# A change to a kernel

A Trainium2 kernel in raw Bass. Each change is traced through the code before it is run; then its result is given, and at the end why.

## The inputs

From the reference program:

~~~python
kernel_name = 'mk_cond_resid_d4_seqx_r8_2f5918'
~~~

The reference program's inputs, by name, type and shape:

~~~text
x: float32 [32, 32, 256]
itok_Bx257_0_4111: int32 [32, 257]
itok_B_37_3939: int32 [32]
itok_B_1_198: int32 [32]
itok_B_0_7: int32 [32]
fside_8xS_0: float32 [8, 32]
L0_cond_Wq: float32 [256, 256]
L0_cond_Wk: float32 [128, 256]
L0_cond_Wv: float32 [128, 256]
L0_cond_Wo: float32 [256, 256]
L0_cond_q_norm_scale: float32 [32]
L0_cond_k_norm_scale: float32 [32]
L0_cond_k_blocks: float32 [4112, 4, 16, 32]
L0_cond_v_blocks: float32 [4112, 4, 16, 32]
L1_cond_weights: float32 [200, 32, 32]
L2_cond_weights: float32 [8, 32, 32]
L3_cond_Wg: float32 [256, 1024]
L3_cond_Wu: float32 [256, 1024]
L3_cond_Wd: float32 [1024, 256]
L3_cond_Ag: float32 [8, 256, 16]
L3_cond_Bg: float32 [8, 16, 1024]
L3_cond_Au: float32 [8, 256, 16]
L3_cond_Bu: float32 [8, 16, 1024]
L3_cond_Ad: float32 [8, 1024, 16]
L3_cond_Bd: float32 [8, 16, 256]
~~~

## The kernel

This version passes the check below. Parts that the changes do not touch are left out, as marked.

~~~python
from contextlib import ExitStack
import concourse.bass as bass
import numpy as np
from concourse import mybir
F32 = mybir.dt.float32
F16 = mybir.dt.float16
F32R = mybir.dt.float32r
I32 = mybir.dt.int32
ALU = mybir.AluOpType
ACT = mybir.ActivationFunctionType
AX = mybir.AxisListType
P = 128
B, T, D = 32, 32, 256
H, G, HD = 8, 4, 32
GS = H // G
HALF = HD // 2
BLOCK, WINDOW = 16, 128
NBLK = 257
CACHE_BLOCKS = 16 * NBLK
GB = P // T
NG = B // GB
NPAIR = NG // 2
KD = D // P
SPAN = WINDOW + T
OLD = 9
SLOTS = 11
WIDTH = SLOTS * BLOCK
BT = 8
NT = B // BT
# ... lines 30 to 33 left out
NW = B * WS
# ... lines 35 to 41 left out
NF = FF // P
NR = 128
# ... lines 44 to 52 left out
def layout(fields):
    at, where = 0, {}
# ... lines 55 to 64 left out
def tables():
# ... lines 66 to 80 left out
    half = np.arange(HALF, dtype=np.float32) / np.float32(HALF)
# ... lines 82 to 97 left out
    put(c, C32, "group", s == (g % NG) * GB + g // NG)
    j, o = np.arange(WIDTH)[None, :] // BLOCK, np.arange(WIDTH)[None, :] % BLOCK
    put(c, C32, "own", (np.minimum(j, OLD - 1) * BT + s % BT) * BLOCK + o + TILE_AT[s // BT % 2])
# ... lines 101 to 107 stand in the diff
     ("wo", 0), "gate4", ("mix", 0), "up4", "gate5", "up5", ("kt", 1),
# ... lines 109 to 130 stand in the diff
VK_BANKS = (1, 2, 3, 4)
Q_BANKS = (5, 6, 1, 2)
QT_BANKS = (3, 4, 5, 6)
MIX_BANKS = ((1, 1), (0, 2))
SMALL = {"slots": (0, 0, NT), "writer": (0, 4, 8), "later": (0, 8, 24), "pos": (7, 0, NG), "lens": (7, 32, 64), "subj": (0, 64, 96),
         "scale": (0, 96, 224), "rows": (0, 224, 224 + WIDTH), "place": (0, 400, 400 + B + NG), "bias": (0, 440, 448),
         "qscale": (0, 448, 512)}
def build(nc, x, table, lens, cond, subj, side, Wq, Wk, Wv, Wo, qs, ks, kb, vb, w1, w2,
          Wg, Wu, Wd, Ag, Bg, Au, Bu, Ad, Bd, c128, c96, c32, out):
    ctx = ExitStack()
    with ctx:
        def sb(name, shape, dt=F32):
            return ctx.enter_context(nc.sbuf_tensor(name, shape, dt))
# ... lines 144 to 154 left out
        table_rows = nc.dram_tensor("table_rows", (2 * TILE_ROWS + NEW_ROWS, KV), F32, kind="Internal").ap()
        mix_rows = nc.dram_tensor("mix_rows", (2, B, T * T), F32, kind="Internal").ap()
        k128 = sb("k128", [P, C128_N])
# ... lines 158 to 164 stand in the diff
            return k96[:, C96[name][0]:C96[name][1]]
        def c3(name):
            return k32[:, C32[name][0]:C32[name][1]]
        ident = c1("ident")
        (gu_raw,), (gu_low,) = share([("gu_raw", [P, 2 * KD, FF], F32)], [("gu_low", [P, 2 * KD, FF], F32R)])
# ... lines 170 to 179 left out
        (mix_raw,), (first_t,), (d_high,) = share(
            [("mix_raw", [B, 2, T * T], F32)], [("first_t", [P, NG, P], F32)], [("d_high", [P, NF * D], F32R)])
        (wq_raw, wk_raw, wv_raw, w_vkq), (b_high,) = share(
            [("wq_raw", [P, 2, D], F32), ("wk_raw", [P, D], F32), ("wv_raw", [P, D], F32),
             ("w_vkq", [P, KD, 512], F32)],
            [("b_high", [NR, 2 * FF], F32R)])
        (wo_raw,), (ad_high,) = share([("wo_raw", [P, 2, GS, G * HD], F32)], [("ad_high", [P, NF * NR], F32R)])
        a_high = sb("a_high", [P, 2 * KD * NR], F32R)
        bd_high = sb("bd_high", [NR, D], F32R)
        w_o = sb("w_o", [P, GS, D])
# ... lines 190 to 222 left out
        adapt = sb("adapt", [NR, B])
# ... lines 224 to 252 left out
        alive = sb("alive", [NW, BLOCK], F16)
        blk_diag = sb("blk_diag", [B, SLOTS, B])
        later_same = sb("later_same", [NW, NW], F16)
        same = sb("same", [NW, SLOTS, NT, BT], F16)
        moved_by = sb("moved_by", [B, WIDTH])
        rows = sb("rows", [B, WIDTH])
# ... lines 259 to 263 left out
        bias = sb("bias", [P, NG])
        R = range(2)
# ... lines 266 to 270 left out
        mask = (sb("mask0", [P, GB, SPAN]), mask1)
        prob = (sb("prob0", [P, GB, 2, SPAN]), prob1)
        p_near = (sb("p_near0", [P, 2 * P]), p_near1)
        prob_near = (sb("prob_near0", [P, 2, GB, T]), prob_near1)
        o_t = (sb("o_t0", [P, GS, GB, T]), o_t1)
        def twin(n):
            return int(n == 1)
        top = [sb(f"top{r}", [P, GB * 2]) for r in R]
        ntop = [sb(f"ntop{r}", [P, GB * 2]) for r in R]
        den = [sb(f"den{r}", [P, GB * 2]) for r in R]
        rden = [sb(f"rden{r}", [P, GB * 2]) for r in R]
# ... lines 282 to 304 left out
        psum = ctx.enter_context(nc.psum_tensor("bank", [P, 8, 512], F32))
        bank = [psum[:, n, :] for n in range(8)]
# ... lines 307 to 316 left out
        wq_in = sem("wq_in")
        wo_in = sem("wo_in")
# ... lines 319 to 330 left out
        k_out = [sem(f"k_out{t}") for t in range(NT)]
        v_out = [sem(f"v_out{t}") for t in range(NT)]
# ... lines 333 to 335 left out
        w_psum = sem("w_psum")
        w_ready = sem("w_ready")
        arg_ready = sem("arg_ready")
        sin_ready = sem("sin_ready")
# ... lines 340 to 343 left out
        k_used = sem("k_used")
# ... lines 345 to 358 left out
        alive_ready = sem("alive_ready")
        bdiag_ready = sem("bdiag_ready")
        brow_psum = sem("brow_psum")
        same_ready = sem("same_ready")
        rows_psum = sem("rows_psum")
# ... lines 364 to 366 left out
        mix_in = sem("mix_in")
        mix_eye = sem("mix_eye")
# ... lines 369 to 377 left out
        firstt_ready = sem("firstt_ready")
        mixer_psum = sem("mixer_psum")
        mixer_ready = sem("mixer_ready")
# ... lines 381 to 384 left out
        top_ready = sem("top_ready")
        ntop_ready = sem("ntop_ready")
        exp_ready = sem("exp_ready")
        rden_ready = sem("rden_ready")
        prob_ready = sem("prob_ready")
# ... lines 390 to 397 left out
        x1_ready = sem("x1_ready")
        mix_psum = sem("mix_psum")
        x3_ready = sem("x3_ready")
# ... lines 401 to 422 left out
        def over(ap, axis, n):
            ap = ap.unsqueeze(axis)
            shape = list(ap.shape)
            shape[axis] = n
            return ap.broadcast_to(shape)
# ... lines 428 to 433 left out
        def small(name, rows=P):
            at = SMALL[name]
# ... lines 436 to 443 left out
        def _(sp):
            sp.dma_start(len_i[:, 0:1], lens.rearrange("(b o) -> b o", o=1)).then_inc(lens_in, 16)
            sp.dma_start(k96[:, :], c96).then_inc(k96_in, 16)
            sp.dma_start(k128[:, 0:C128["hide"][0]], c128[:, 0:C128["hide"][0]]).then_inc(k128_in, 16)
            sp.dma_start(wk_raw[:, :], Wk).then_inc(wvk_in, 16)
            sp.dma_start(wv_raw[:, :], Wv).then_inc(wvk_in, 16)
# ... lines 450 to 460 stand in the diff
                    for g in range(G):
                        lo = int(TILE_AT[t % 2])
                        sp.dma_start(table_rows[lo:lo + TILE_ROWS, at + g * HD:at + (g + 1) * HD].rearrange(
                            "(p o) d -> p o d", o=BLOCK),
                            raw[:, g * BLOCK * HD:(g + 1) * BLOCK * HD].rearrange("p (o d) -> p o d", d=HD)
                        ).then_inc(out_sem[t], 16)
            def new_rows(half):
                sp.wait_ge(v_ready, 2 * half + 2)
                sp.wait_ge(k_ready, half + 1)
# ... lines 470 to 472 left out
            def mix_blocks():
                sp.wait_ge(mix_out, 32)
                for n, block in enumerate((first_bd, second_bd)):
                    for s in range(GB):
                        sp.dma_start(block[s * T:(s + 1) * T, :, s * T:(s + 1) * T],
                                     mix_rows[n, :, :].rearrange("(g s) (c d) -> s c g d", s=GB, d=T)[s]
                                     ).then_inc(mix_back, 16)
            def gate_up(name, src, a, c):
                sp.dma_start(gu_raw[:, a * KD:(a + 1) * KD, c], src.rearrange("(k p) f -> p k f", p=P)[:, :, c]
                             ).then_inc(w_in[name], 16)
# ... lines 483 to 488 stand in the diff
            for a, src in enumerate((Ag, Au)):
                for k in range(KD):
                    at = (a * KD + k) * NR
                    sp.dma_start(a_raw[:, at:at + NR].rearrange("p (n r) -> p n r", r=RANK),
                                 src[:, k * P:(k + 1) * P, :].rearrange("n p r -> p n r")).then_inc(w_in["a"], 16)
            gate_up("g0", Wg, 0, lower)
            sp.wait_ge(zero_set, 2)
            mix_blocks()
            for a, src in enumerate((Bg, Bu)):
# ... lines 498 to 504 stand in the diff
            for half in range(2):
                sp.dma_start(d_raw[:, half * half_d:(half + 1) * half_d].rearrange("p (k d) -> p k d", k=NF // 2),
                             Wd[half * FF // 2:(half + 1) * FF // 2, :].rearrange("(k p) f -> p k f", p=P)
                             ).then_inc(w_in[f"d{half}"], 16)
            sp.wait_ge(ssum_ready, SUMS)
# ... lines 510 to 512 left out
            sp.dma_start(bd_raw[:, :], Bd.rearrange("n r f -> (n r) f")).then_inc(w_in["bd"], 16)
            for t in range(2, NT):
                for r in R:
                    sp.wait_ge(kv_in[r], 16 * (GB + 1) * 2)
                scatter_rows(t)
            def store(m):
                for r in R:
                    sp.wait_ge(y_ready, 2 * m + r + 1)
# ... lines 521 to 525 left out
            sp.wait_ge(y_out, 16 * NG)
        LOADS = {name: {"a": 2 * KD, "ad": NF}.get(name, 1) for name in SPLITS}
        @block.gpsimd
        def _(pool):
            pool.memset(ones[:, :], 1.0).then_inc(ones_set, 1)
            pool.memset(first_bd[:, :, :], 0.0).then_inc(zero_set, 1)
            pool.memset(second_bd[:, :, :], 0.0).then_inc(zero_set, 1)
            def load_blocks(t):
                for dst, src, seen, done in ((k_raw, kb, k_out, k_in), (v_raw, vb, v_out, v_in)):
                    if t:
                        pool.wait_ge(seen[t - 1], 16 * G)
                    pool.indirect_dma_start(dst, None, src.rearrange("n g o d -> n (g o d)"),
                                            bass.IndirectOffsetOnAxis(ap=blk_i[0:BK, t:t + 1], axis=0)).then_inc(done, 16)
            pool.wait_ge(blk_ready, 1)
            load_blocks(0)
            pool.wait_ge(cond_in, 16)
            pool.wait_ge(subj_in, 16)
            for n, (w, i) in enumerate(((w1, cond_i), (w2, subj_i))):
                pool.indirect_dma_start(mix_raw[:, n, :], None, w.rearrange("n c d -> n (c d)"),
# ... lines 545 to 551 stand in the diff
                pool.wait_ge(k_out[t], 16 * G)
                pool.wait_ge(v_out[t], 16 * G)
                pool.wait_ge(new_out, 32)
# ... lines 555 to 564 left out
            def normalise(n, r):
                for half in range(2):
                    pool.wait_ge(rden_ready, 2 * n + half + 1)
                    s = slice(2 * half, 2 * half + 2)
                    v = prob[twin(n)][:, s, :, 0:P].rearrange("p s c i -> p (s c) i")
                    scale = rden[r][:, 4 * half:4 * half + 4]
                    pool.tensor_tensor(v, v, over(scale, 2, P), ALU.mult).then_inc(prob_ready, 1)
                    pool.tensor_tensor(prob_near[twin(n)][:, :, s, :].rearrange("p c s i -> p s c i"),
                                       prob[twin(n)][:, s, :, P:SPAN],
                                       over(scale.rearrange("p (s c) -> p s c", c=2), 3, T),
# ... lines 575 to 580 stand in the diff
                        load_blocks(step[1])
                    elif step[0] == "gather":
                        if m + 2 < NPAIR:
# ... lines 584 to 590 stand in the diff
        @block.scalar
        def _(act):
            act.dma_start(tab_i[:, :], table).then_inc(tab_in, 16)
# ... lines 594 to 597 left out
            act.dma_start(subj_i[:, :], subj.rearrange("(b o) -> b o", o=1)).then_inc(subj_in, 16)
            act.dma_start(cond_i[:, :], cond.rearrange("(b o) -> b o", o=1)).then_inc(cond_in, 16)
            def take_xt(half, k):
                act.wait_ge(xt_psum, 2 * half + k + 1)
# ... lines 602 to 608 stand in the diff
                for k in range(KD):
                    take_xt(half, k)
            act.wait_ge(arg_ready, 1)
            act.activation(trig[:, :, :, :].rearrange("p a g f -> p (a g f)"),
                           rest[:, :, :, :].rearrange("p a g f -> p (a g f)"), ACT.Sin).then_inc(sin_ready, 1)
            def take_vk(i):
# ... lines 615 to 619 left out
                act.copy(new_kv[:, 2 * i:2 * i + 2, KH:KV], src[:, :, 0:KH]).then_inc(v_ready, 1)
            def square_q(i):
                act.wait_ge(q_psum, i + 1)
                act.wait_ge(ssum_ready, i + 1)
                act.activation(sq[i % 2][:, :], bank[Q_BANKS[i]][:, :], ACT.Square).then_inc(sq_ready, 1)
            def root(at, lo, hi):
                act.wait_ge(meansq_ready, at)
                act.activation(rms[:, lo:hi], meansq[:, lo:hi], ACT.Sqrt).then_inc(rms_ready, 1)
            def take_qt(i):
                act.wait_ge(qt_psum, i + 1)
                src = bank[QT_BANKS[i]][:, :].rearrange("p (n s c) -> p (n s) c", n=2, s=GB)
                for c in range(2):
# ... lines 632 to 640 stand in the diff
                                bank[6][:, :].rearrange("p (k g h d) -> p k g h d", k=KD, g=G, h=GS)[:, :, :, h, :])
            last.then_inc(w_ready, 1)
# ... lines 643 to 657 stand in the diff
                    if n == 1:
# ... lines 659 to 666 stand in the diff
                            last = act.activation(v, v, ACT.Exp, bias=ntop[r][:, j:j + 1], scale=qscale[:, n, j:j + 1],
                                                  accum_out=den[r][:, j:j + 1])
                        last.then_inc(exp_ready, 1)
                elif stage == "pt0":
                    act.wait_ge(pfar_psum, 2 * n + 1)
                    act.copy(p_far[r][:, 0:2, :].rearrange("p s c -> p (s c)"), b[2][:, :]).then_inc(pfar0_ready, 1)
                elif stage == "pv":
                    act.wait_ge(o_psum, n + 1)
                    act.copy(o_t[twin(n)][:, :, :, :].rearrange("p h s t -> p s h t"), heads(b)).then_inc(o_ready, 1)
                elif stage == "mix":
                    act.wait_ge(mix_psum, n + 1)
                    act.wait_ge(bias_ready, 1)
                    act.activation(xs[:, n, :], b[2][:, 0:D], ACT.Identity, bias=bias[:, n:n + 1]).then_inc(x3_ready, 1)
# ... lines 680 to 683 left out
            def take_high(name):
                act.wait_ge(w_in[name], 16 * LOADS[name])
                act.copy(WEIGHTS[name][1], WEIGHTS[name][0]).then_inc(high_ready, 1)
            def h_high_part(m, f):
                act.wait_ge(hf_ready, NF * m + f + 1)
                act.copy(h_high[:, f, :], hf[f % 2][:, :]).then_inc(hhigh_ready, 1)
            def ffn(piece, m):
                if piece == "adapt":
                    act.wait_ge(lowraw_ready, m + 1)
                    act.copy(low_high[:, :], low_raw[:, :]).then_inc(lowhigh_ready, 1)
                if piece.startswith("up"):
                    f = int(piece[2:])
                    act.wait_ge(gu_psum, NF * m + f + 1)
                    act.activation(th[f % 3][:, :], FFN_BANKS[f % 3][:, 0:PAIR_TOK], ACT.Tanh,
                                   scale=0.5).then_inc(tanh_ready, 1)
# ... lines 699 to 701 left out
                    h_high_part(m, NF - 1)
                elif piece == "down_lora1":
# ... lines 704 to 710 stand in the diff
                    elif step[0] in ("split", "high"):
                        take_high(step[1])
                    elif step[0] == "prod":
                        act.wait_ge(mixer_psum, step[1] + 1)
                        act.copy(mixer[:, 4 * step[1]:4 * step[1] + 4, :].rearrange("p g c -> p (g c)"),
                                 bank[MIX_BANKS[step[1]][1]][:, :]).then_inc(mixer_ready, 1)
# ... lines 717 to 723 stand in the diff
            for piece in FFN_PIECES:
                ffn(piece, NPAIR - 1)
        @block.vector
        def _(dve):
# ... lines 728 to 741 left out
            dve.tensor_scalar(diag_len[:, :], c3("eye32"), len_f[:, 0:1], None, ALU.mult).then_inc(pos_ready, 1)
# ... lines 743 to 754 left out
            dve.tensor_copy(blk_i[:, :], small("slots", BP)).then_inc(blk_ready, 1)
            then(dve.tensor_copy(wblk_f[:, :], small("writer", NW)[:, 0:1]))
# ... lines 757 to 763 left out
            dve.scalar_tensor_tensor(later_same[:, :], wblk_rows, wblk_f[:, 0:1], c9("later"), ALU.is_equal, ALU.mult
                                     ).then_inc(later_ready, 1)
            dve.wait_ge(k128_in, 16)
            dve.tensor_scalar(thresh[:, :], small("lens"), -BIG, BIG * WINDOW, ALU.mult, ALU.add)
            then(dve.scalar_tensor_tensor(angle[:, :, :], over(small("pos"), 2, HALF), c1("tok"),
                                          over(c1("freq"), 1, NG), ALU.add, ALU.mult))
# ... lines 770 to 779 left out
            dve.tensor_scalar(r2[:, 1, :], r2[:, 1, :], -float(np.pi / 2), None, ALU.add).then_inc(arg_ready, 1)
# ... lines 781 to 783 left out
            dve.scalar_tensor_tensor(alive[:, :], later_writes, 0.0, written[:, :], ALU.is_equal, ALU.mult
                                     ).then_inc(alive_ready, 1)
# ... lines 786 to 791 left out
            dve.tensor_scalar(diag_subj[:, :], c3("eye32"), subj_f[:, 0:1], None, ALU.mult).then_inc(scale_ready, 1)
            dve.wait_ge(brow_psum, 1)
            dve.tensor_scalar(same[:, :, :, :].rearrange("w j t b -> w (j t b)"), blk_rows, wblk_f[:, 0:1], None,
                              ALU.is_equal).then_inc(same_ready, 1)
            def rope_table(n):
                for a, (dst, t) in enumerate(((rope_c, 1), (rope_s, 0))):
                    scale = small("scale")[:, a * 2 * HD:(a + 1) * 2 * HD].rearrange("p (n d) -> p n d", n=2)[:, n, :]
                    last = dve.tensor_tensor(dst[:, n, :, :].rearrange("p g (a f) -> p g a f", a=2),
                                             over(trig[:, t, :, :], 2, 2),
                                             over(scale.rearrange("p (a f) -> p a f", a=2), 1, NG), ALU.mult)
                then(last)
            dve.wait_ge(scale_psum, 1)
            dve.wait_ge(sin_ready, 1)
            dve.tensor_scalar(adapt[:, :], small("subj"), c1("adapter"), None, ALU.is_equal)
# ... lines 806 to 814 left out
            def k_products(i):
                dve.wait_ge(v_ready, i + 1)
                n = slice(2 * i % KHALF, 2 * i % KHALF + 2)
                products(by_head(k_sin[i // 2][:, n, :], G), by_head(k_cos[i // 2][:, n, :], G),
                         by_head(bank[VK_BANKS[i]][:, :].rearrange("p (t c) -> p t c", t=2)[:, :, KH:KV], G), 0,
                         slice(2 * i, 2 * i + 2), G).then_inc(k_used, 1)
# ... lines 821 to 828 left out
            def k_finish(j):
                lo, hi = 16 * j, 16 * (j + 1)
                sum_squares(j, 2 * j + 2, lo)
                mean_squares(j + 1, lo, hi)
                dve.wait_ge(k_used, 2 * j + 2)
                k3 = k_sin[j][:, :, :].rearrange("p t c -> p (t c)")
                then(dve.tensor_tensor(k3, k3, k_cos[j][:, :, :].rearrange("p t c -> p (t c)"), ALU.add))
                dve.wait_ge(rms_ready, j + 1)
                then(dve.reciprocal(rstd[:, lo:hi], rms[:, lo:hi]))
# ... lines 838 to 852 stand in the diff
            then(dve.scalar_tensor_tensor(moved_by[:, :], won, 0.0, moved_by[:, :], ALU.is_gt, ALU.mult))
            then(dve.tensor_tensor(rows[:, :], moved_by[:, :], own, ALU.add))
            width = WIDTH
            for k in (3, 2, 1, 0):
                width -= 1 << k
                last = dve.copy_predicated(rows[:, 0:width], over(bits[:, k], 1, width), rows[:, 1 << k:width + (1 << k)])
# ... lines 859 to 866 stand in the diff
                dve.wait_ge(q_psum, NPAIR)
                groups = slice(2 * i, 2 * i + 2)
                products(by_head(q_sin[:, groups, :], H), by_head(q_cos[:, groups, :], H),
                         by_head(bank[Q_BANKS[i]][:, :].rearrange("p (t c) -> p t c", t=2), H), 1, groups, H
# ... lines 871 to 902 left out
            def attention(stage, n, r, b, pair):
                first = isinstance(pair, int) and pair == 0
# ... lines 905 to 911 left out
                elif stage == "scores":
                    dve.wait_ge(mask_ready, n + 1)
                    for half in range(2):
                        dve.wait_ge(scores_psum, 2 * n + half + 1)
                        dve.nop(nofuse=True)
                        for j in range(4 * half, 4 * half + 4):
                            s = (j // 2) % 2
                            last = dve.tensor_tensor_reduce(
                                prob[twin(n)][:, j // 2, j % 2, :], b[(2, 0)[half] + j % 2][:, s * SPAN:(s + 1) * SPAN],
                                mask[twin(n)][:, j // 2, :], 1.0, -3.0e38, ALU.add, ALU.max, top[r][:, j:j + 1])
                        last.then_inc(top_ready, 1)
                        dve.wait_ge(top_ready, 2 * n + half + 1)
# ... lines 924 to 929 stand in the diff
                        q = slice(4 * half, 4 * half + 4)
                        dve.reciprocal(rden[r][:, q], den[r][:, q]).then_inc(rden_ready, 1)
                elif stage == "pt1":
# ... lines 933 to 936 left out
                    dve.tensor_copy(p_near[twin(n)][:, :], b[0][:, 0:2 * P]).then_inc(pnear_ready, 1)
                elif stage == "wo":
                    dve.wait_ge(wo_psum, n + 1)
                    dve.tensor_tensor(xs[:, n, :], b[0][:, 0:D], xs[:, n, :], ALU.add).then_inc(x1_ready, 1)
# ... lines 941 to 948 left out
            def h_whole(m, f):
                b = FFN_BANKS[f % 3]
                at = NF * m + f + 1
                dve.wait_ge(tanh_ready, at)
                dve.scalar_tensor_tensor(gs[f % 2][:, :], th[f % 3][:, :], 1.0, b[:, 0:PAIR_TOK], ALU.add,
                                         ALU.mult).then_inc(gs_ready, 1)
                dve.wait_ge(gs_ready, at)
                dve.scalar_tensor_tensor(hf[f % 2][:, :], b[:, PAIR_TOK:], 0.5, gs[f % 2][:, :], ALU.mult,
                                         ALU.mult).then_inc(hf_ready, 1)
            def ffn(piece, m):
# ... lines 959 to 985 left out
                elif piece == "tail2":
                    for r in R:
                        dve.wait_ge(down_psum, 2 * m + r + 1)
                        dve.wait_ge(x3_ready, 2 * m + r + 1)
# ... lines 990 to 996 stand in the diff
                    elif step[0] == "mask":
                        if 2 * m + 2 + step[1] < NG:
                            make_mask(2 * m + 2 + step[1])
                    elif step[0] == "first":
                        dve.wait_ge(firstt_psum, step[1] + 1)
                        dve.tensor_copy(first_t[:, 4 * step[1]:4 * step[1] + 4, :].rearrange("p g c -> p (g c)"),
                                        bank[MIX_BANKS[step[1]][0]][:, :]).then_inc(firstt_ready, 1)
                    elif step[0] in ("split", "low"):
                        take_low(step[1])
                    elif step[0] in STAGES:
                        stage, r = step
                        attention(stage, 2 * m + 2 + r, r, HIGH_BANKS if first_pair and r else LOW_BANKS, pair)
            def take_low(name):
# ... lines 1010 to 1016 stand in the diff
            for piece in FFN_PIECES:
                ffn(piece, NPAIR - 1)
        @block.tensor
        def _(pe):
# ... lines 1021 to 1027 left out
            pe.matmul(small("slots", BP), own_blk[:, :, :].rearrange("s j b -> s (j b)"), c3("tile"), start=True, stop=True)
# ... lines 1029 to 1039 left out
            last.then_inc(w_psum, 1)
# ... lines 1041 to 1056 left out
            def project_vk(i):
                pe.wait_ge(xt_ready, 2 + 2 * (i // 2))
                project(i, VK_BANKS[i], slice(0, KV), vk_psum)
            def project_q(i):
                if i >= 2:
                    pe.wait_ge(k_used, i - 1)
                project(i, Q_BANKS[i], slice(KV, 512), q_psum)
            def turn_q(i):
                if i == 0:
                    pe.wait_ge(k_used, 4)
                pe.wait_ge(q_used, i + 1)
                for n in range(2):
                    for h in range(GS):
                        dst = bank[QT_BANKS[i]][:, n * GS * P:(n + 1) * GS * P].rearrange(
                            "p (s h t) -> p h s t", s=GB, h=GS)[:, h, :, :]
                        for k, part in enumerate((q_cos, q_sin)):
                            last = pe.matmul(dst, part[:, 2 * i + n, h * KH:(h + 1) * KH], ident, start=(k == 0),
                                             stop=(k == 1))
                last.then_inc(qt_psum, 1)
            pe.wait_ge(w_ready, 1)
            project_vk(0)
            pe.wait_ge(scale_ready, 1)
# ... lines 1079 to 1084 stand in the diff
            pe.wait_ge(wq_in, 16)
            for k in range(KD):
                for j in range(2):
# ... lines 1088 to 1110 stand in the diff
            for s in range(GB):
# ... lines 1112 to 1117 stand in the diff
            for s in range(GB):
                last = pe.matmul(bank[0][s * T:(s + 1) * T, at:at + NG], side_b[:, :], c3("group")[:, s * NG:(s + 1) * NG],
# ... lines 1120 to 1125 left out
            at = SMALL["qscale"][1:]
            for q in range(2 * GS):
                e, h = q // GS, q % GS
                last = pe.matmul(bank[0][q * T:(q + 1) * T, at[0]:at[1]], c1("eye"),
                                 q_spread[:, h, e, :, :, :].rearrange("p n s c -> p (n s c)"), start=True, stop=True,
# ... lines 1131 to 1149 stand in the diff
                last.then_inc(mixer_psum, 1)
            def attention(stage, n, r, b, pair):
                first = isinstance(pair, int) and pair == 0
                if stage == "kt":
                    pe.wait_ge(kv_in[r], (pair + 1) * (GB + 1) * 16)
                    if first and r == 0:
# ... lines 1156 to 1160 left out
                    elif first:
                        pe.wait_ge(qt_ready, 3)
# ... lines 1163 to 1170 stand in the diff
                        pe.transpose(b[0][:, s * P:(s + 1) * P], far[r][:, s, 0:G * HD], ident)
                    pe.transpose(b[1][:, 0:P], near[r][:, 0:G * HD], ident).then_inc(kt_psum, 1)
                elif stage == "scores":
                    pe.wait_ge(far_kt_ready, n + 1)
                    pe.wait_ge(near_kt_ready, n + 1)
                    if first and r == 0:
                        pe.wait_ge(qt_ready, 1)
                    elif first:
                        pe.wait_ge(qt_ready, NPAIR)
# ... lines 1180 to 1187 stand in the diff
                        for s in range(2):
                            for c in range(2):
                                q = slice(64 * c, 64 * c + 64)
                                last = pe.matmul(b[(2, 0)[half] + c][:, s * SPAN:(s + 1) * SPAN],
                                                 q_bd[q, n, 2 * half + s, :, :, :].rearrange("p c h t -> p (c h t)"),
                                                 k_t[twin(n)][q, 2 * half + s, :], start=True, stop=True)
                        last.then_inc(scores_psum, 1)
# ... lines 1195 to 1200 stand in the diff
                    last.then_inc(pfar_psum, 1)
                    if half:
                        pe.wait_ge(prob_ready, 4 * n + 4)
                        for c in range(2):
                            last = pe.transpose(b[0][:, c * P:(c + 1) * P],
                                                prob_near[twin(n)][:, c, :, :].rearrange("p s i -> p (s i)"), ident)
                        last.then_inc(pnear_psum, 1)
                elif stage == "pv":
                    pe.wait_ge(pfar0_ready, n + 1)
                    pe.wait_ge(pfar1_ready, n + 1)
                    if first and r == 0:
                        pe.wait_ge(mixer_ready, 1)
# ... lines 1213 to 1234 left out
                elif stage == "mix":
                    pe.wait_ge(x1_ready, n + 1)
                    pe.wait_ge(mixer_ready, n // 4 + 1)
                    pe.matmul(b[2][:, 0:D], mixer[:, n, :], xs[:, n, :],
                              start=True, stop=True).then_inc(mix_psum, 1)
                elif stage == "xt":
                    pe.wait_ge(x3_ready, n + 1)
                    if not first and r == 0:
                        pe.wait_ge(top_ready, 2 * n + 4)
# ... lines 1244 to 1254 left out
            def ffn(piece, m):
# ... lines 1256 to 1265 left out
                elif piece.startswith("gate") or piece.startswith("up"):
                    a = int(piece.startswith("up"))
                    f = int(piece[-1])
                    if piece == "gate0":
# ... lines 1270 to 1274 left out
                        if isinstance(m, int) and m == 0:
                            pe.wait_ge(split_ready, SPLITS.index("b0") + 1)
# ... lines 1277 to 1307 left out
                        down(r, k)
            def down(r, k):
# ... lines 1310 to 1316 stand in the diff
                    elif step[0] == "use":
                        pe.wait_ge(split_ready, SPLITS.index(step[1]) + 1)
                    elif step[0] == "first":
                        turn_first(step[1])
                    elif step[0] == "prod":
                        compose(step[1])
# ... lines 1323 to 1329 stand in the diff
            for piece in FFN_PIECES:
                ffn(piece, NPAIR - 1)
NAMES = [("x", "x"), ("itok_Bx257_0_4111", "table"), ("itok_B_37_3939", "lens"), ("itok_B_1_198", "cond"),
         ("itok_B_0_7", "subj"), ("fside_8xS_0", "side"), ("L0_cond_Wq", "Wq"), ("L0_cond_Wk", "Wk"),
         ("L0_cond_Wv", "Wv"), ("L0_cond_Wo", "Wo"), ("L0_cond_q_norm_scale", "qs"), ("L0_cond_k_norm_scale", "ks"),
# ... lines 1335 to 1354 left out
~~~

## The check

Each version is built for the chip and then run in the instruction-level simulator with its race detector on. The run must end, and the outputs must be finite and agree with the reference within bounds. A version can fail by a data race, a semaphore race, a deadlock, NaN or inf, wrong values, a read of memory that it has not written, or a refusal by the build. The simulator fills memory that was never written with NaN and refuses most reads of bytes that still belong to an earlier tile.

## Change 1, to the kernel above

~~~diff
--- before.py
+++ after.py
@@ -101,7 +101,7 @@
     return a, b, c
 FFN_PIECES = (["lora", "adapt"] + [f"{k}{f}" for f in range(NF) for k in ("gate", "up")]
               + ["down00", "down01", "down10", "down11", "down_lora0", "down_lora1", "tail0", "tail1", "tail2"])
-STAGES = ["kt", "scores", "den", "pt0", "pt1", "pv", "wo", "mix", "xt", "xf"]
+STAGES = ["kt", "exp0", "exp1", "norm0", "norm1", "scores", "den", "pt0", "pt1", "pv", "wo", "mix", "xt", "xf"]
 LOOP_ORDER = (
     [("kt", 0), "lora", "adapt", ("scores", 0), ("mask", 1), "gate0", ("den", 0), "up0", "gate1", "up1",
      ("pt0", 0), "gate2", ("pt1", 0), "up2", "gate3", ("pv", 0), ("gather", 0), "up3",
@@ -109,22 +109,27 @@
      "gate6", "up6", ("scores", 1), ("mask", 2), "gate7", ("den", 1), "up7", ("xt", 0), ("xf", 0), "down00", "down01", ("pt0", 1),
      "down10", ("pt1", 1), "down11", "down_lora0", ("pv", 1), ("gather", 1),
      "down_lora1", ("wo", 1), "tail0", ("mix", 1), "tail1", ("xt", 1), "tail2", ("xf", 1)])
-START_ORDER = (
-    [("mask", 0), ("kt", 0), ("scores", 0), ("mask", 1), ("kt", 1), ("den", 0), ("high", "a"), ("high", "g0"),
-     ("scores", 1), ("first", 0), ("pt0", 0), ("prod", 0), ("pt1", 0), ("den", 1), ("gather", 0), ("gather", 1), ("load", 2),
-     ("low", "a"), ("low", "g0"), ("pv", 0), ("pt0", 1), ("wo", 0), ("high", "b0"), ("pt1", 1), ("mix", 0), ("pv", 1),
-     ("xt", 0), ("xf", 0), ("low", "b0"), ("wo", 1), ("high", "u0"), ("low", "u0"), ("mix", 1), ("xt", 1), ("xf", 1),
-     ("high", "b1")])
+START_PE = [("kt", 0), ("scores", 0), ("first", 0), ("kt", 1), ("pt0", 0), ("scores", 1), ("pt1", 0), ("prod", 0),
+            ("pv", 0), ("wo", 0), ("mix", 0), ("pt0", 1), ("xt", 0), ("pt1", 1), ("pv", 1), ("wo", 1), ("mix", 1), ("xt", 1)]
+START_ACT = [("kt", 0), ("exp0", 0), ("exp1", 0), ("pt0", 0), ("high", "a"), ("prod", 0), ("exp0", 1), ("pv", 0), ("exp1", 1),
+             ("pt0", 1), ("mix", 0), ("high", "g0"), ("xf", 0), ("high", "b0"), ("pv", 1), ("high", "u0"), ("mix", 1),
+             ("xf", 1), ("high", "b1")]
+START_DVE = [("mask", 0), ("kt", 0), ("scores", 0), ("mask", 1), ("first", 0), ("norm0", 0), ("kt", 1), ("norm1", 0),
+             ("scores", 1), ("pt1", 0), ("low", "a"), ("wo", 0), ("norm0", 1), ("mask", 2), ("norm1", 1), ("pt1", 1),
+             ("low", "g0"), ("xf", 0), ("wo", 1), ("low", "b0"), ("xf", 1), ("low", "u0")]
+START_POOL = [("gather", 0), ("gather", 1), ("load", 2)]
 FIRST_ORDER = (
-    [("use", "a"), "lora", "adapt", ("low", "b1"), ("mask", 0), ("use", "g0"), "gate0", ("first", 1), ("use", "u0"), ("use", "b1"),
-     "up0",
-     ("kt", 0), ("prod", 1), ("scores", 0), ("mask", 1), "gate1", "up1", ("den", 0), "gate2",
-     "up2", ("pt0", 0), ("pt1", 0), ("split", "g1"), "gate3", ("pv", 0), ("split", "u1"), "up3", ("wo", 0), ("use", "g1"), "gate4", ("mix", 0),
+    [("use", "a"), "lora", "adapt", ("use", "g0"), "gate0", ("low", "b1"), ("use", "u0"), ("use", "b1"), ("kt", 0), "up0",
+     ("scores", 0), ("mask", 1), "gate1", ("first", 1), "up1", ("den", 0), ("prod", 1), "gate2", "up2",
+     ("pt0", 0), ("pt1", 0), ("split", "g1"), "gate3", ("pv", 0), ("split", "u1"), "up3", ("wo", 0), ("use", "g1"), "gate4",
+     ("mix", 0),
      ("gather", 0), ("load", 3), ("use", "u1"), "up4", ("split", "d0"), "gate5", "up5", ("kt", 1), ("split", "d1"),
      "gate6", "up6", ("scores", 1), ("mask", 2), "gate7", ("den", 1), ("split", "ad"), "up7", ("xt", 0), ("xf", 0),
      ("use", "d0"), ("use", "d1"), "down00", "down01", ("split", "bd"), ("pt0", 1), "down10", ("pt1", 1), "down11",
      ("use", "ad"), "down_lora0", ("pv", 1), ("gather", 1), "down_lora1", ("wo", 1), "tail0", ("mix", 1), "tail1",
      ("xt", 1), ("use", "bd"), "tail2", ("xf", 1)])
+def pair_is_first(order):
+    return order in (START_PE, START_ACT, START_DVE)
 SPLITS = ("a", "g0", "b0", "u0", "b1", "g1", "u1", "d0", "d1", "ad", "bd")
 SUMS = 6
 KHALF = NG // 2
@@ -158,7 +163,7 @@
         k96 = sb("k96", [NW, C96_N])
         k32 = sb("k32", [B, C32_N])
         ones = sb("ones", [P, P])
-        primer = sb("primer", [P, 1])
+        primer = sb("primer", [P, 3])
         def c1(name):
             return k128[:, C128[name][0]:C128[name][1]]
         def c9(name):
@@ -450,11 +455,6 @@
             sp.dma_start(xs[:, 4:8, :], x[16:32, :, :].rearrange("(g s) t d -> (s t) g d", s=GB)).then_inc(x_in[1], 16)
             sp.dma_start(wq_raw[:, :, :], Wq.rearrange("(a p) d -> p a d", p=P)).then_inc(wq_in, 16)
             sp.dma_start(k128[:, C128["hide"][0]:], c128[:, C128["hide"][0]:]).then_inc(masks_in, 16)
-            for a in range(2):
-                for h in range(GS):
-                    sp.dma_start(wo_raw[:, a, h, :].rearrange("p (g d) -> p g d", g=G),
-                                 Wo[a * P:(a + 1) * P, :].rearrange("p (g h d) -> p g h d", g=G, h=GS)[:, :, h, :]
-                                 ).then_inc(wo_in, 16)
             def scatter_rows(t):
                 for raw, come, out_sem, at in ((k_raw, k_in, k_out, 0), (v_raw, v_in, v_out, KH)):
                     sp.wait_ge(come, 16 * (t + 1))
@@ -483,6 +483,11 @@
             scatter_rows(0)
             new_rows(0)
             new_rows(1)
+            for a in range(2):
+                for h in range(GS):
+                    sp.dma_start(wo_raw[:, a, h, :].rearrange("p (g d) -> p g d", g=G),
+                                 Wo[a * P:(a + 1) * P, :].rearrange("p (g h d) -> p g h d", g=G, h=GS)[:, :, h, :]
+                                 ).then_inc(wo_in, 16)
             sp.wait_ge(mix_eye, 1)
             for n in range(2):
                 sp.dma_start(mix_rows[n, :, :], mix_raw[:, n, :]).then_inc(mix_out, 16)
@@ -498,7 +503,7 @@
                 sp.dma_start(b_raw[:, a * FF:(a + 1) * FF], src.rearrange("n r f -> (n r) f")).then_inc(w_in[f"b{a}"], 16)
                 if a == 0:
                     gate_up("u0", Wu, 1, lower)
-                    scatter_rows(1)
+            scatter_rows(1)
             gate_up("g1", Wg, 0, upper)
             gate_up("u1", Wu, 1, upper)
             sp.wait_ge(mixer_psum, 2)
@@ -545,7 +550,6 @@
                                         bass.IndirectOffsetOnAxis(ap=i[:, :], axis=0)).then_inc(mix_in, 16)
             pool.indirect_dma_start(side_b[:, :], None, side,
                                     bass.IndirectOffsetOnAxis(ap=subj_i[:, :], axis=0)).then_inc(side_in, 16)
-            load_blocks(1)
             def prepare(n, r):
                 t = n // 2
                 pool.wait_ge(place_ready, 1)
@@ -575,6 +579,7 @@
                                        ALU.mult).then_inc(prob_ready, 1)
             for r in R:
                 prepare(r, r)
+            load_blocks(1)
             def pair_steps(order, m):
                 for step in order:
                     if step[0] == "load":
@@ -584,7 +589,7 @@
                             prepare(2 * m + 4 + step[1], step[1])
                     elif step[0] == "den":
                         normalise(2 * m + 2 + step[1], step[1])
-            pair_steps(START_ORDER, -1)
+            pair_steps(START_POOL, -1)
             pair_steps(FIRST_ORDER, 0)
             for m in range(1, NPAIR - 1):
                 pair_steps(LOOP_ORDER, m)
@@ -602,7 +607,7 @@
                 act.copy(x_t[:, k, 4 * half:4 * half + 4, :].rearrange("p g t -> p (g t)"),
                          bank[1 + 2 * half + k][:, :]).then_inc(xt_ready, 1)
             act.wait_ge(ones_set, 1)
-            act.activation(primer[:, :], ones[:, 0:1], ACT.Sin)
+            act.activation(primer[:, 0:1], ones[:, 0:1], ACT.Sin)
             act.wait_ge(w_psum, 1)
             act.copy(w_vkq[:, :, 0:KV], bank[5][:, :].rearrange("p (k c) -> p k c", k=KD)).then_inc(w_ready, 1)
             for half in range(2):
@@ -632,9 +637,11 @@
                     last = act.mul(q_bd[:, 2 * i:2 * i + 2, :, c, :, :].rearrange("p n s h t -> p (n s) (h t)"), src,
                                    c1("pair")[:, c:c + 1])
                 last.then_inc(qt_ready, 1)
+            act.activation(primer[:, 1:2], ones[:, 0:1], ACT.Sqrt)
             for i in range(4):
                 take_vk(i)
-            root(1, 0, KHALF * G)
+                if i == 2:
+                    root(1, 0, KHALF * G)
             act.wait_ge(w_psum, 2)
             for h in range(GS):
                 last = act.copy(w_vkq[:, :, KV + h * KH:KV + (h + 1) * KH].rearrange("p k (g d) -> p k g d", g=G),
@@ -643,15 +650,15 @@
             root(2, KHALF * G, NG * G)
             for i in range(4):
                 square_q(i)
-            act.wait_ge(w_psum, 3)
-            act.copy(w_o[:, :, :].rearrange("p h d -> p (h d)"), bank[7][:, :]).then_inc(w_ready, 1)
             act.wait_ge(bias_psum, 1)
             act.copy(bias[:, :], small("bias")).then_inc(bias_ready, 1)
             take_qt(0)
             root(3, NG * G, NG * (G + H))
-            act.activation(primer[:, :], ones[:, 0:1], ACT.Exp)
+            act.activation(primer[:, 2:3], ones[:, 0:1], ACT.Exp)
             for i in range(1, NPAIR):
                 take_qt(i)
+            act.wait_ge(w_psum, 3)
+            act.copy(w_o[:, :, :].rearrange("p h d -> p (h d)"), bank[7][:, :]).then_inc(w_ready, 1)
             def attention(stage, n, r, b, pair):
                 first = isinstance(pair, int) and pair == 0
                 if stage == "kt":
@@ -659,8 +666,8 @@
                         return
                     act.wait_ge(kt_psum, n + 1)
                     act.copy(k_t[twin(n)][:, :, 0:P], b[0][:, :].rearrange("p (s i) -> p s i", s=GB)).then_inc(far_kt_ready, 1)
-                elif stage == "scores":
-                    for half in range(2):
+                elif stage in ("scores", "exp0", "exp1"):
+                    for half in range(2) if stage == "scores" else (int(stage[3]),):
                         act.wait_ge(ntop_ready, 2 * n + half + 1)
                         for j in range(4 * half, 4 * half + 4):
                             v = prob[twin(n)][:, j // 2, j % 2, :]
@@ -704,7 +711,7 @@
                     act.wait_ge(lowdraw_ready, m + 1)
                     act.copy(lowd_high[:, :], lowd_raw[:, :]).then_inc(lowdhigh_ready, 1)
             def steps(order, m, pair):
-                first_pair = order is START_ORDER
+                first_pair = pair_is_first(order)
                 for step in order:
                     if isinstance(step, str):
                         ffn(step, m)
@@ -717,7 +724,7 @@
                     elif step[0] in STAGES:
                         stage, r = step
                         attention(stage, 2 * m + 2 + r, r, HIGH_BANKS if first_pair and r else LOW_BANKS, pair)
-            steps(START_ORDER, -1, 0)
+            steps(START_ACT, -1, 0)
             steps(FIRST_ORDER, 0, 1)
             for m in range(1, NPAIR - 1):
                 steps(LOOP_ORDER, m, m + 1)
@@ -838,15 +845,6 @@
                 dve.tensor_tensor(by_head(new_kv[:, 4 * j:4 * j + 4, 0:KH], G), by_head(k_sin[j][:, :, :], G),
                                   over(rstd[:, lo:hi].rearrange("p (t h) -> p t h", h=G), 3, HD), ALU.mult
                                   ).then_inc(k_ready, 1)
-            k_products(0)
-            rope_table(1)
-            k_products(1)
-            k_finish(0)
-            k_products(2)
-            k_products(3)
-            k_finish(1)
-            dve.wait_ge(mix_in, 32)
-            dve.tensor_scalar(mix_raw[:, :, ::T + 1], mix_raw[:, :, ::T + 1], 1.0, None, ALU.add).then_inc(mix_eye, 1)
             dve.wait_ge(rows_psum, 1)
             won, own = small("rows", B), c3("own")
             then(dve.scalar_tensor_tensor(moved_by[:, :], won, float(TILE_ROWS - 1), own, ALU.add, ALU.subtract))
@@ -859,8 +857,17 @@
                 if k:
                     then(last)
             last.then_inc(shift_ready, 1)
+            k_products(0)
+            rope_table(1)
+            k_products(1)
+            k_finish(0)
+            k_products(2)
+            k_products(3)
+            k_finish(1)
             dve.wait_ge(place_psum, 1)
             dve.tensor_copy(place_i[:, :], small("place")).then_inc(place_ready, 1)
+            dve.wait_ge(mix_in, 32)
+            dve.tensor_scalar(mix_raw[:, :, ::T + 1], mix_raw[:, :, ::T + 1], 1.0, None, ALU.add).then_inc(mix_eye, 1)
             def q_sums(i):
                 sum_squares(i, 4 + i + 1, NG * G + 16 * i)
             def q_rotate(i):
@@ -924,6 +931,19 @@
                         q = slice(4 * half, 4 * half + 4)
                         dve.scalar_tensor_tensor(ntop[r][:, q], top[r][:, q], -1.0, qscale[:, n, q], ALU.mult, ALU.mult
                                                  ).then_inc(ntop_ready, 1)
+                elif stage in ("norm0", "norm1"):
+                    half = int(stage[4])
+                    dve.wait_ge(exp_ready, 2 * n + half + 1)
+                    q = slice(4 * half, 4 * half + 4)
+                    dve.reciprocal(rden[r][:, q], den[r][:, q]).then_inc(rden_ready, 1)
+                    dve.wait_ge(rden_ready, 2 * n + half + 1)
+                    s = slice(2 * half, 2 * half + 2)
+                    v = prob[twin(n)][:, s, :, 0:P].rearrange("p s c i -> p (s c) i")
+                    dve.tensor_tensor(v, v, over(rden[r][:, q], 2, P), ALU.mult).then_inc(prob_ready, 1)
+                    dve.tensor_tensor(prob_near[twin(n)][:, :, s, :].rearrange("p c s i -> p s c i"),
+                                      prob[twin(n)][:, s, :, P:SPAN],
+                                      over(rden[r][:, q].rearrange("p (s c) -> p s c", c=2), 3, T),
+                                      ALU.mult).then_inc(prob_ready, 1)
                 elif stage == "den":
                     for half in range(2):
                         dve.wait_ge(exp_ready, 2 * n + half + 1)
@@ -990,7 +1010,7 @@
                         dve.tensor_tensor(row(xs, 2 * m + r), FFN_BANKS[3 - r][:, 0:D], row(xs, 2 * m + r), ALU.add
                                           ).then_inc(y_ready, 1)
             def steps(order, m, pair):
-                first_pair = order is START_ORDER
+                first_pair = pair_is_first(order)
                 for step in order:
                     if isinstance(step, str):
                         ffn(step, m)
@@ -1010,7 +1030,7 @@
                 dve.wait_ge(high_ready, SPLITS.index(name) + 1)
                 raw, high, low = WEIGHTS[name]
                 dve.tensor_tensor(low, raw, high.bitcast(F32), ALU.subtract).then_inc(split_ready, 1)
-            steps(START_ORDER, -1, 0)
+            steps(START_DVE, -1, 0)
             steps(FIRST_ORDER, 0, 1)
             for m in range(1, NPAIR - 1):
                 steps(LOOP_ORDER, m, m + 1)
@@ -1079,6 +1099,13 @@
             pe.matmul(small("scale"), ones[0:1, :], scale_row[:, :, :, :].rearrange("p a n d -> p (a n d)"),
                       start=True, stop=True)
             pe.matmul(small("subj"), ones[0:B, :], diag_subj[:, :], start=True, stop=True).then_inc(scale_psum, 1)
+            pe.wait_ge(alive_ready, 1)
+            pe.wait_ge(same_ready, 1)
+            for j in range(SLOTS):
+                at = SMALL["rows"][1] + j * BLOCK
+                last = pe.matmul(bank[0][0:B, at:at + BLOCK], same[:, j, :, :].rearrange("w t b -> w (t b)"), alive[:, :],
+                                 start=True, stop=True)
+            last.then_inc(rows_psum, 1)
             project_vk(1)
             project_vk(2)
             project_vk(3)
@@ -1088,23 +1115,6 @@
                     last = pe.transpose(bank[6][:, (2 * k + j) * P:(2 * k + j + 1) * P],
                                         wq_raw[:, j, k * P:(k + 1) * P], ident)
             last.then_inc(w_psum, 1)
-            pe.wait_ge(w_ready, 2)
-            pe.wait_ge(alive_ready, 1)
-            pe.wait_ge(same_ready, 1)
-            for j in range(SLOTS):
-                at = SMALL["rows"][1] + j * BLOCK
-                last = pe.matmul(bank[0][0:B, at:at + BLOCK], same[:, j, :, :].rearrange("w t b -> w (t b)"), alive[:, :],
-                                 start=True, stop=True)
-            last.then_inc(rows_psum, 1)
-            project_q(0)
-            project_q(1)
-            project_q(2)
-            project_q(3)
-            pe.wait_ge(wo_in, 64)
-            for h in range(GS):
-                for a in range(2):
-                    last = pe.transpose(bank[7][:, h * D + a * P:h * D + (a + 1) * P], wo_raw[:, a, h, :], ident)
-            last.then_inc(w_psum, 1)
             pe.wait_ge(shift_ready, 1)
             at = SMALL["place"][1]
             pe.transpose(bank[0][:, at:at + B], rows[:, 0:P], ident[0:B, 0:B])
@@ -1112,6 +1122,11 @@
                 last = pe.matmul(bank[0][s * T:(s + 1) * T, at + B:at + B + NG], rows[:, P:SPAN],
                                  c3("group")[:, s * NG:(s + 1) * NG], start=True, stop=True, tile_position=(0, s * T))
             last.then_inc(place_psum, 1)
+            pe.wait_ge(w_ready, 2)
+            project_q(0)
+            project_q(1)
+            project_q(2)
+            project_q(3)
             turn_q(0)
             pe.wait_ge(side_in, 16)
             at = SMALL["bias"][1]
@@ -1131,19 +1146,22 @@
                                  tile_position=(0, q * T))
             last.then_inc(qscale_psum, 1)
             turn_q(3)
+            pe.wait_ge(wo_in, 64)
+            for h in range(GS):
+                for a in range(2):
+                    last = pe.transpose(bank[7][:, h * D + a * P:h * D + (a + 1) * P], wo_raw[:, a, h, :], ident)
+            last.then_inc(w_psum, 1)
             def turn_first(half):
                 if half == 0:
                     pe.wait_ge(mix_back, 2 * GB * 16)
                     pe.wait_ge(top_ready, 2)
                 else:
-                    pe.wait_ge(x1_ready, 1)
+                    pe.wait_ge(top_ready, 6)
                 for g in range(4):
                     last = pe.transpose(bank[MIX_BANKS[half][0]][:, g * P:(g + 1) * P], first_bd[:, 4 * half + g, :], ident)
                 last.then_inc(firstt_psum, 1)
             def compose(half):
                 pe.wait_ge(firstt_ready, half + 1)
-                if half:
-                    pe.wait_ge(x3_ready, 1)
                 for g in range(4):
                     last = pe.matmul(bank[MIX_BANKS[half][1]][:, g * P:(g + 1) * P], first_t[:, 4 * half + g, :],
                                      second_bd[:, 4 * half + g, :], start=True, stop=True)
@@ -1163,8 +1181,6 @@
                     else:
                         pe.wait_ge(x1_ready, n)
                         pe.wait_ge(o_ready, n)
-                        if n == 2:
-                            pe.wait_ge(firstt_ready, 2)
                         if r == 0:
                             pe.wait_ge(xf_ready, n - 1)
                     for s in range(GB):
@@ -1180,8 +1196,6 @@
                         pe.wait_ge(w_ready, 3)
                     else:
                         pe.wait_ge(x3_ready, n)
-                        if n == 2:
-                            pe.wait_ge(mixer_ready, 2)
                         if r == 0:
                             pe.wait_ge(xf_ready, n)
                     for half in range(2):
@@ -1195,6 +1209,8 @@
                 elif stage in ("pt0", "pt1"):
                     half = int(stage[2])
                     pe.wait_ge(prob_ready, 4 * n + 2 * half + 1)
+                    if isinstance(n, int) and n == 2:
+                        pe.wait_ge(mixer_ready, 2)
                     for j in range(4):
                         last = pe.transpose(b[2 + half][:, j * P:(j + 1) * P],
                                             prob[twin(n)][:, 2 * half + j // 2, j % 2, 0:P], ident)
@@ -1310,7 +1326,7 @@
                 product(FFN_BANKS[3 - r][:, 0:D], [x[:, k, r * P:(r + 1) * P] for x in m_h],
                         [w[:, k, :] for w in w_d], k == 0, False)
             def steps(order, m, pair):
-                first_pair = order is START_ORDER
+                first_pair = pair_is_first(order)
                 for step in order:
                     if isinstance(step, str):
                         ffn(step, m)
@@ -1323,7 +1339,7 @@
                     elif step[0] in STAGES:
                         stage, r = step
                         attention(stage, 2 * m + 2 + r, r, HIGH_BANKS if first_pair and r else LOW_BANKS, pair)
-            steps(START_ORDER, -1, 0)
+            steps(START_PE, -1, 0)
             steps(FIRST_ORDER, 0, 1)
             for m in range(1, NPAIR - 1):
                 steps(LOOP_ORDER, m, m + 1)
~~~

### Trace

1. Hunks in diff order.
- STAGES gains exp0/1 and norm0/1. START_ORDER splits into START_PE/ACT/DVE/POOL. FIRST_ORDER is reshuffled: mask, low b1, kt 0, first 1, prod 1.
- `primer` becomes [P, 3].
- SP: the wo loads go after `new_rows(1)`; `scatter_rows(1)` goes after the b1 load.
- Pool: `load_blocks(1)` goes after the `prepare` loop; START_POOL is used.
- ACT: a Sqrt primer is added, `root(1)` follows `take_vk(2)`, the bank 7 `w_o` copy follows all `take_qt`, and exp0/exp1 are added.
- DVE: the rows/shift work goes ahead of `k_products` and `rope_table(1)`; `mix_eye` goes after `place_ready`; norm0/norm1 are added.
- PE: the rows matmuls (bank 0) go ahead of `project_vk(1)`; the place matmuls (bank 0) ahead of `w_ready` 2; the wo transposes (bank 7) after `turn_q(3)`.
- PE: `turn_first(1)` waits `top_ready` 6, `compose(1)` loses its `x3_ready` wait, two n == 2 waits go, and pt gains `mixer_ready` 2.

2. Do the new counts on `prob_ready` fit? For n=0, norm0 adds 2 and norm1 adds 2; for n=1 likewise, so DVE brings the count to 8. PE waits 1 and 3 for n=0, 5 and 7 (8 for near) for n=1. Pool first increments for n=2, after `rden_ready` 5. That comes from DVE's `den` for n=2, behind all eight DVE increments on a FIFO engine. The two sources are therefore ordered, and `rden_ready` counts 1 to 4 within START.

3. Does START hang? PE kt0 and scores0 need ACT kt0 and DVE mask0, kt0. PE first0 waits `top_ready` 2 (DVE scores0) and `mix_back`; SP reaches it through `mix_eye`, which DVE issues before the q work. PE kt1 precedes pt0 0; pt0 0 needs norm0 0, which needs exp0 0 and DVE first0, both reachable. PE scores1 needs DVE kt1, which follows norm0 0. pt1 0 needs norm1 0. prod0 then lets ACT reach exp0 1, fed by DVE scores1. wo0 on DVE needs ACT pv0, which stands before exp1 1. pt0 1 needs norm0 1, after wo0. ACT pt0 1 stands before mix0, and PE xt0 comes after pt0 1. No cycle shows.

4. Split order: ACT highs run a, g0, b0, u0, b1, and DVE lows the same, with b1 in FIRST_ORDER. This matches SPLITS. For masks, ("mask", 2) at m=-1 is `2 * m + 2 + 2` = 2, and FIRST's masks give 3 and 4, so none is missed or repeated. mask[0] for n=2 is overwritten after DVE scores0.

5. Mixer half 1 uses banks 0 and 2. `turn_first(1)` waits `top_ready` 6, the end of DVE's score reads for n=2 in the low banks. `compose(1)` waits `firstt_ready` 2, and bank 2 was also drained by `top_ready` 6. Then pt0 for n=2, the next bank 2 writer, waits `mixer_ready` 2. The removed waits are replaced.

6. Pool and SP: gather needs `k_out[1]`, from `scatter_rows(1)`, which needs `k_in` 32 from `load_blocks(1)`, issued before gather. The wo loads wait on nothing. PE's `wo_in` wait is fed, and ACT copies bank 7 after w_psum 3; scores1's wait on `w_ready` 3 guards bank 7 afterwards. d_high over first_t: ACT reaches d0 after prod 1 waited `mixer_psum` 2.

7. Now bank 0 in the prologue. PE's sequence is: matmul into `small("scale")` (bank 0, columns 96 to 224), matmul into `small("subj")` (columns 64 to 96) with `.then_inc(scale_psum, 1)`, then `pe.wait_ge(alive_ready, 1)`, `pe.wait_ge(same_ready, 1)`, then 11 matmuls into `bank[0][0:B, at:at + BLOCK]`, columns 224 to 400, partitions 0 to 31.
DVE's sequence is: `alive_ready`, `scale_ready`, `same_ready`, then `dve.wait_ge(scale_psum, 1)`, `dve.wait_ge(sin_ready, 1)`, then `dve.tensor_scalar(adapt[:, :], small("subj"), ...)`, reading bank 0 on all partitions.
Does anything hold the rows matmuls until that read ends? Both PE waits are met by increments that DVE issues before it waits for `scale_psum`. So neither follows the `adapt` read. PE runs straight from scale_psum into the rows matmuls while DVE starts reading the same bank and quadrant 0.

8. Was this ordered before? The old rows matmuls stood behind `pe.wait_ge(w_ready, 2)`. ACT gave that after `root(1, ...)`, which waited `meansq_ready` 1, which DVE gives in `k_finish(0)`, after `adapt` and after `rope_table(1)`. That wait now stands after the place matmuls, so the protection went with it.

9. A second instance: `rope_table(1)` reads `small("scale")` after DVE has issued `shift_ready` and `k_products(0)`. PE waits only `shift_ready` 1 before the place transposes and the four tiles of matmuls at `tile_position=(0, s * T)`, which write bank 0, columns 400 to 440, in all quadrants. Nothing orders that DVE read before those writes.

10. Are disjoint columns harmless? The Trainium skill on PSUM says a TensorE write and a VectorE read in one bank and quadrant at once collide even at disjoint columns, raising PSUM_COLLISION, with the reads mostly returning wrong data. The code elsewhere orders same-bank accesses: `k_products` waits `v_ready`, so DVE reads a VK bank only after ACT has; `pos` and `lens` sit in bank 7 apart from bank 0. Lines 806 to 814 are left out, but PE's two waits before the rows matmuls are met by increments that DVE issues before `adapt`, so these lines cannot order it before PE's rows matmuls.

11. Other additions: `primer` columns are distinct. The norm operands are SBUF on DVE with a broadcast second input, legal. `k_finish(0)` waits `rms_ready` 1, which ACT now gives after `take_vk(2)`; that needs `vk_psum`, which PE reaches without DVE's k work. No hang closes there.

12. Weighing: semaphore counts, stage orders and buffer reuse close on the printed lines. What remains open is bank 0: the rows matmuls against the `adapt` (and scale) reads, and later the place matmuls against `rope_table(1)`. The first is unordered on every schedule and likely overlaps in time, since both start on scale_psum. The forecast is a PSUM bank conflict reported as a data race. The doubt is whether the detector counts disjoint columns of one bank.

Verdict before the run: it fails with a data race (chance of passing: 27 in 100).

### Result

The version failed with a data race.

~~~text
PsumBankConflict: PSUM bank conflict (core 0): DVE READ(bank) and the earlier PE WRITE(bank) both use PSUM bank 0, partitions 0-31, and nothing orders them: the earlier instruction is PE instruction #45 and engine DVE is only synchronized with PE instructions through #34.
Prior Instruction I-1649 :  PE Matmult out=[dt.float32@bank_set+384:[[4096, 32], [1, 16]]] in=[dt.float16@alive_set:[[16, 96], [1, 16]], dt.float16@same_set+320:[[352, 96], [1, 32]]] start_tensor_calc=True stop_tensor_calc=True tile_size=(128, 32) tile_position=(0, 0)  update:S[rows_psum]++1
Current Instruction I-917 : DVE TensorScalarPtr wait:S[sin_ready]>=1 out=[dt.float32@adapt_set:[[32, 128], [1, 32]]] in=[dt.float32@bank_set+64:[[4096, 128], [1, 32]], dt.float32@k128_set+167:[[504, 128], [1, 1]]] op0=AluOpType.is_equal reverse0=False op1=AluOpType.bypass reverse1=False apply_transpose=False is_tensor_scalar_addr=False is_scalar_tensor_tensor=False is_tensor_tensor_scan=False negate_second_output=False 
~~~

## Trying a fix

Step 7 found it: DVE I-917 is the `adapt` read at offset 64; PE #45 (I-1649) is the eleventh rows matmul, offset 384; DVE knows PE only through #34. Step 9's pair needs curing too. PE must wait until both `adapt` and `rope_table(1)` have read bank 0.

~~~diff
--- before.py
+++ after.py
@@ -367,4 +367,5 @@
         same_ready = sem("same_ready")
         rows_psum = sem("rows_psum")
+        bank0_read = sem("bank0_read")
         shift_ready = sem("shift_ready")
         place_psum = sem("place_psum")
@@ -807,5 +808,9 @@
                                              over(trig[:, t, :, :], 2, 2),
                                              over(scale.rearrange("p (a f) -> p a f", a=2), 1, NG), ALU.mult)
-                then(last)
+                if n:
+                    last.then_inc(bank0_read, 1)
+                    dve.wait_ge(bank0_read, 1)
+                else:
+                    then(last)
             dve.wait_ge(scale_psum, 1)
             dve.wait_ge(sin_ready, 1)
@@ -846,4 +851,5 @@
                                   over(rstd[:, lo:hi].rearrange("p (t h) -> p t h", h=G), 3, HD), ALU.mult
                                   ).then_inc(k_ready, 1)
+            rope_table(1)
             dve.wait_ge(rows_psum, 1)
             won, own = small("rows", B), c3("own")
@@ -859,5 +865,4 @@
             last.then_inc(shift_ready, 1)
             k_products(0)
-            rope_table(1)
             k_products(1)
             k_finish(0)
@@ -1100,4 +1105,5 @@
                       start=True, stop=True)
             pe.matmul(small("subj"), ones[0:B, :], diag_subj[:, :], start=True, stop=True).then_inc(scale_psum, 1)
+            pe.wait_ge(bank0_read, 1)
             pe.wait_ge(alive_ready, 1)
             pe.wait_ge(same_ready, 1)
~~~

`rope_table(1)` is DVE's last read of `small("scale")` and follows `adapt` in DVE's queue, so one count on it orders both reads before the rows and place matmuls. It needs only `scale_psum` and `sin_ready`, so likely no cycle. The open risks are one more semaphore, a second printed use of the table hidden in left-out lines, and bank conflicts later in the reordered start that this first failure hid. Chance of passing: 66 in 100.

The patched version passed the check.

The run confirms that the reads and writes of bank 0 are now ordered; it was not run on a chip. The patch cures the fault. It gives up one part of the change: `rope_table(1)` again precedes the rows work, and the rows matmuls, with `project_vk(1)` behind them, wait for it. "A second printed use of the table" is wrong: `rope_table(1)` is the one printed call; that `rope_table(0)` stands in left-out lines is a guess.

## Why change 1 failed

The deciding rule is on the Trainium skill's PSUM page, and the run agrees: two engines in one bank and quadrant collide even at disjoint columns. In the passing kernel `pe.wait_ge(w_ready, 2)` protected these lines, through `root(1, ...)` and `meansq_ready`, likely given by `mean_squares` inside `k_finish(0)`; the body of `mean_squares` is left out. A chip that overlaps the two accesses raises PSUM_COLLISION and the read may be wrong (not run).

The trace in hindsight. Step 7 decided it, with step 8 naming the lost protection.

Step 6 is false in "The wo loads wait on nothing": on SP they now stand behind `new_rows(1)`, with waits `v_ready` 4 and `k_ready` 2. Step 12 is false in "both start on scale_psum": the matmuls wait `alive_ready` and `same_ready`, and the read also waits `sin_ready`, as the message shows.

The result settles the doubt over disjoint columns: the checker counts them. Step 9's second fault, place against `rope_table(1)`, was not reported by the failing run. The patched version lacks it, since PE waits for that table before the rows matmuls and so before the place matmuls. Step 5 rested on the unprinted `LOW_BANKS`; step 8 on the left-out `mean_squares`.

To carry over. When PE writes are moved earlier past a wait, list every other engine's reads and writes of the same PSUM bank and quadrant, whatever the columns. Check that each pair is still ordered one way or the other: PE waits for a count given once that access has ended, not merely for an earlier instruction of that engine, or the other engine waits until PE's writes have ended.
